# A change to a kernel

A Trainium2 kernel in raw Bass. Each change is traced through the code before it is run; then its result is given, and at the end why.

## The inputs

From the reference program:

~~~python
kernel_name = 'mk_audio_tower_d2_tok_audfeat1024_r4_413e8f'
~~~

The reference program's inputs, by name, type and shape:

~~~text
x: float32 [8, 128, 256]
L0_tok_W: float32 [256, 128]
L0_tok_b: float32 [256]
L0_attn_Wq: float32 [256, 256]
L0_attn_Wk: float32 [256, 256]
L0_attn_Wv: float32 [256, 256]
L0_attn_Wo: float32 [256, 256]
L0_attn_bo: float32 [256]
L0_ffn_gate_w: float32 [8, 256]
L0_ffn_gate_b: float32 [8]
L0_ffn_w1: float32 [8, 256, 1024]
L0_ffn_b1: float32 [8, 1024]
L0_ffn_w2: float32 [8, 1024, 256]
L0_ffn_b2: float32 [8, 256]
L1_attn_ln_gamma: float32 [256]
L1_attn_ln_beta: float32 [256]
L1_attn_Wq: float32 [256, 256]
L1_attn_bq: float32 [256]
L1_attn_Wk: float32 [256, 256]
L1_attn_bk: float32 [256]
L1_attn_Wv: float32 [256, 256]
L1_attn_bv: float32 [256]
L1_attn_Wo: float32 [256, 256]
L1_attn_bo: float32 [256]
L1_attn_mu: float32 [1, 1, 1, 1]
L1_ffn_weight: float32 [256, 256]
L1_ffn_bias: float32 [256]
~~~

## The kernel

This version passes the check below. Parts that the changes do not touch are left out, as marked.

~~~python
from contextlib import ExitStack
import concourse.bass as bass
from concourse import mybir
F32 = mybir.dt.float32
BF16 = mybir.dt.bfloat16
I32 = mybir.dt.int32
U32 = mybir.dt.uint32
U8 = mybir.dt.uint8
U16 = mybir.dt.uint16
ALU = mybir.AluOpType
ACT = mybir.ActivationFunctionType
AX = mybir.AxisListType.X
P = 128
B, C_IN, T = 8, 128, 256
D, HEADS = 256, 16
# ... lines 16 to 18 left out
TOKENS = TILES * P
# ... lines 20 to 22 left out
TOPK = 2
PAIRS = HEADS // 2
MOE_TILES = (TOKENS * TOPK + EXPERTS * (P - 1)) // P
SLOTS = MOE_TILES * P
# ... lines 27 to 37 left out
EARLY = 6
W1_BUFS = 3
EARLY_TILES, EARLY_BATCHES = 8, 5
PREPARED = 112 * 1024
# ... lines 42 to 47 stand in the diff
def wait(eng, sem, count):
    if not (isinstance(count, int) and count <= 0):
        eng.wait_ge(sem, count)
def stages(batch, first, last):
    return not isinstance(batch, int) or first <= batch <= last
# ... lines 53 to 59 left out
def tower_kernel(nc, a, out):
    with ExitStack() as ctx:
        def sb(name, shape, dt):
            return ctx.enter_context(nc.sbuf_tensor(name, shape, dt))
# ... lines 64 to 66 left out
        ident = sb("ident", [P, P], F32)
# ... lines 68 to 75 left out
        tok_b = sb("tok_b", [P, D], F32)
        bo0 = sb("bo0", [P, D], F32)
        bv1 = sb("bv1", [P, D], F32)
        bo1 = sb("bo1", [P, D], F32)
# ... lines 80 to 85 stand in the diff
        iota8 = sb("iota8", [P, EXPERTS], F32)
        w8s = sb("w8s", [P, 4], F32)
        iota_t = sb("iota_t", [P, MOE_TILES], F32)
        cand = sb("cand", [P, 1], I32)
# ... lines 90 to 100 left out
        passed = sb("passed", [P, MOE_TILES], BF16)
# ... lines 102 to 189 left out
        stackq1, stackk1 = [carve([HEADS, T], BF16, 2)], [carve([HEADS, T], BF16, 2)]
        n_xh = carve([QT, D], F32, 4)
        n_xT = carve([DC, T], F32, 4)
        n_qkp = [carve([3, DC, T], BF16, 2) for _ in range(2)]
        n_qkr = [carve([DC, T], F32, 4) for _ in range(2)]
# ... lines 195 to 233 left out
        psum = ctx.enter_context(nc.psum_tensor("psum", [P, 8, 512], F32))
# ... lines 235 to 263 left out
        y_st = [sem(f"y_st{u}") for u in range(2)]
        o_out = [sem(f"o_out{u}") for u in range(2)]
        y_in = [sem(f"y_in{u}") for u in range(2)]
        S = {n: sem(n) for n in names}
        x_in = [sem(f"x_in{u}") for u in range(2)]
        LAST = B - 1
# ... lines 270 to 299 left out
            for e in experts:
                n = eng.value_load(cnt[0:1, e:e + 1], min_val=0, max_val=TOKENS)
                eng.dma_start(xg[bass.ds(n + e * CAP, P), :], zeros[:]).then_inc(S["zfill"], 16)
        EARLY_VALID, EARLY_GRID, EARLY_READ, EARLY_E, EARLY_STEPS = 1, 5, 8, 9, 11
# ... lines 304 to 309 stand in the diff
        ROUNDER = 1.5 * 2.0 ** 20
        W8_STEPS = 11
        SCALE_STEP = 6
        BACK_STEP = SCALE_STEP + 2
# ... lines 314 to 321 left out
        def quantised(dve, link, x, scale, y, e, t):
            link(dve.tensor_scalar(y, x, scale, FP8_MAX, ALU.mult, ALU.min))
            link(dve.tensor_single_scalar(e, y.bitcast(I32), EXPONENT, op=ALU.bitwise_and))
            link(dve.tensor_scalar(e.bitcast(F32), e.bitcast(F32), 2.0 ** -6, ROUNDER, ALU.max, ALU.mult))
            link(dve.scalar_tensor_tensor(out=t, in0=y, scalar=-FP8_MAX, in1=e.bitcast(F32), op0=ALU.max, op1=ALU.add))
        def moe_tiles(iteration):
            for i in range(-3, MOE_TILES):
                iteration(i, i % 2)
        def has(i):
            return 0 <= i < MOE_TILES
# ... lines 332 to 338 left out
        def projected(b, which):
# ... lines 340 to 344 left out
        HALF = HC // 2
        with nc.Block() as block:
            @block.sync
            def _(sp):
# ... lines 349 to 361 left out
                for i, name in enumerate(["L1_attn_Wq", "L1_attn_Wk", "L1_attn_Wv", "L1_attn_Wo"]):
                    sp.dma_start(wraw[:, 4 + i], a[name].rearrange("(j p) i -> p j i", p=P)).then_inc(S["w_in"], 16)
                sp.dma_start(graw[0:EXPERTS, :], a["L0_ffn_gate_w"]).then_inc(S["w_in"], 16)
                sp.dma_start(b1raw[0:EXPERTS, :], a["L0_ffn_b1"]).then_inc(S["w_in"], 16)
                for dst, name in ((bv1, "L1_attn_bv"), (bo1, "L1_attn_bo")):
                    spread_row(dst, name, S["w_in"])
                sp.wait_ge(S["consts"], 15)
                sp.wait_ge(S["set_done"], 1)
                sp.dma_start(xg[TOKENS:TOKENS + P, :], zeros[:]).then_inc(S["zfill"], 16)
                sp.dma_start(stackk[SHIFT_ROW:SHIFT_ROW + 1].rearrange("o u h t -> o (u h t)").rearrange("o (a b) -> o a b", b=P),
                             onesb[0:2 * HEADS * QT, :]).then_inc(S["w_in"], 16)
                with nc.allow_non_contiguous_dma(reason="256 scalars each, one per partition"):
                    sp.dma_start(ffn_b[:], a["L1_ffn_bias"].rearrange("(j p) -> p j", p=P)).then_inc(S["w_in"], 16)
                    for i, name in enumerate(["L1_attn_ln_gamma", "L1_attn_ln_beta", "L1_attn_bq", "L1_attn_bk"]):
                        if i < 2:
                            sp.dma_start(cols[:, i, :], a[name].rearrange("(j p) -> p j", p=P)).then_inc(S["w_in"], 16)
                            continue
                        for j in range(DC):
                            sp.dma_start(cols[:, i, j:j + 1], a[name][j * P:(j + 1) * P].rearrange("(h d o) -> d h o", h=HALVES, o=1)
                                         ).then_inc(S["w_in"], 16)
# ... lines 382 to 386 left out
                def spread(b, u, part, which, done, landed):
                    sp.wait_ge(done, b + 1)
# ... lines 389 to 391 left out
                    stack = (stackq, stackk)[which]
                    for slot in (Q_SLOTS, K_SLOTS)[which][part]:
                        sp.dma_start(stack[DH * slot:DH * (slot + 1), u].rearrange("d h t -> d (h t)"),
                                     qkp[which][:, part].rearrange("p j t -> p (j t)")).then_inc(landed, 16)
                def iteration(b, u, k):
# ... lines 397 to 402 left out
                    if isinstance(b, int) and b == 1:
                        sp.wait_ge(S["wT_mm"], WT_STEPS)
# ... lines 405 to 429 left out
                def spread(b, u, part, which, done, landed):
                    sp.wait_ge(done, b + 1)
                    if part == 0 and which == 0:
                        settled(sp)
                        wait(sp, S["s2_mm"], PAIRS * (b - 1))
                    stack = (stackq1, stackk1)[which]
                    for slot in (Q_SLOTS, K_SLOTS)[which][part]:
                        sp.dma_start(stack[u][DH * slot:DH * (slot + 1)].rearrange("d h t -> d (h t)"),
                                     n_qkp[which][:, part].rearrange("p j t -> p (j t)")).then_inc(landed, 16)
                def tile(i, u):
                    if i == 2:
                        sp.dma_start(w8, a["L1_ffn_weight"].rearrange("(j p) i -> p j i", p=P)).then_inc(S["w8_in"], 16)
                    if i + 3 == EARLY_TILES:
# ... lines 443 to 446 left out
                    if has(i + 3) and i + 3 >= 1:
                        wait(sp, S["tx_mm"], i + 2)
                        load_tile(sp, i + 3)
                        wait(sp, S["l1_hi"], i + 4 - W1_BUFS)
# ... lines 451 to 453 left out
                    if has(i):
                        sp.wait_ge(S["y_ev"], i + 1)
                        sp.dma_start(yg[i * P:(i + 1) * P, :], yt[:, u]).then_inc(y_st[u], 16)
# ... lines 457 to 460 left out
                    if i == 35:
                        spread(0, 0, 1, 0, S["n_qm"], S["n_stkq"])
                        spread(0, 0, 1, 1, S["n_km"], S["n_stkk"])
                    if i == 36:
# ... lines 465 to 471 stand in the diff
                        spread(b + 1, 1 - u, 1, 0, S["n_qm"], S["n_stkq"])
                        spread(b + 1, 1 - u, 1, 1, S["n_km"], S["n_stkk"])
                        spread(b + 1, 1 - u, 2, 0, S["n_ql"], S["n_stkq"])
# ... lines 475 to 482 left out
            def _(pool):
                pool.memset(ident[:], 0.0).then_inc(S["consts"], 1)
                pool.wait_ge(S["consts"], 1)
                pool.affine_select(out=ident[:], in_=ident[:], compare_op=ALU.not_equal, fill=1.0, base=0,
                                   pattern=[[-1, P]], channel_multiplier=1).then_inc(S["consts"], 1)
                pool.memset(half_exp[:], -0.5).then_inc(S["consts"], 1)
                pool.memset(identb[:], 0.0).then_inc(S["consts"], 1)
                pool.memset(causal[:], 0.0).then_inc(S["consts"], 1)
                pool.memset(before[:], 0.0).then_inc(S["consts"], 1)
                pool.memset(onesb[:], 1.0).then_inc(S["consts"], 1)
                pool.memset(ones_row[:], 1.0).then_inc(S["consts"], 1)
                pool.memset(run[:], 0.0).then_inc(S["consts"], 1)
                pool.iota(iota8[:], pattern=[[1, EXPERTS]], base=0, channel_multiplier=0,
                          allow_small_or_imprecise_dtypes=True).then_inc(S["consts"], 1)
                pool.iota(iota_t[:], pattern=[[1, MOE_TILES]], base=0, channel_multiplier=0,
                          allow_small_or_imprecise_dtypes=True).then_inc(S["consts"], 1)
                pool.iota(cand[:], pattern=[[1, 1]], base=0, channel_multiplier=1).then_inc(S["consts"], 1)
                pool.wait_ge(S["consts"], 12)
                pool.affine_select(out=before[:], in_=before[:], compare_op=ALU.is_ge, fill=1.0, base=0,
                                   pattern=[[-1, P]], channel_multiplier=1).then_inc(S["consts"], 1)
                pool.affine_select(out=identb[:], in_=identb[:], compare_op=ALU.not_equal, fill=1.0, base=0,
                                   pattern=[[-1, P]], channel_multiplier=1).then_inc(S["consts"], 1)
                pool.affine_select(out=causal[:], in_=causal[:], compare_op=ALU.is_ge, fill=NEG, base=0,
                                   pattern=[[-1, P]], channel_multiplier=1).then_inc(S["consts"], 1)
# ... lines 507 to 510 left out
                def norm_scale(b, n, got, s_eps, s_rstd):
                    pool.wait_ge(got, QT * (b + 1))
                    settled(pool)
                    pool.tensor_scalar(veps[:, n, :], mv[:, n, :, 1], LN_EPS, None, ALU.add).then_inc(s_eps, 1)
                    pool.wait_ge(s_eps, b + 1)
                    pool.tensor_tensor(rstd[:, n, :], veps[:, n, :], half_exp[:], ALU.pow).then_inc(s_rstd, 1)
                def iteration(b, u, k):
                    if stages(b - 1, 0, LAST):
                        if isinstance(b, int) and b == 1:
                            pool.wait_ge(S["w_in"], LATE_LOADS)
                        pool.wait_ge(S["xh_done"], QT * b)
                        v = h[:, bass.ds((b - 1) * QT, QT), :]
                        pool.tensor_tensor(v, v, bo0[:].rearrange("p (o d) -> p o d", o=1).to_broadcast([P, QT, D]),
                                           ALU.add).then_inc(S["hbo_done"], 1)
# ... lines 525 to 537 left out
                def scale1(b, n, got, s_eps, s_rstd):
                    pool.wait_ge(got, QT * (b + 1))
                    settled(pool)
                    scale, shift = (1.0 + LN1_EPS, LN_EPS * LN1_EPS) if n == 0 else (1.0, LN_EPS)
# ... lines 542 to 547 stand in the diff
                    for u in range(2):
                        pool.wait_ge(y_st[u], 16 * ((done + 1 - u) // 2))
                    wait(pool, S["comb_done"], 4 * b)
                    for c in range(TOPK):
                        for q in range(QT):
                            pool.indirect_dma_start(
                                out=n_y[:, c, q, :], out_offset=None, in_=yg[0:done * P, :],
                                in_offset=bass.IndirectOffsetOnAxis(ap=pos[:, c, b * QT + q:b * QT + q + 1], axis=0)
                            ).then_inc(y_in[b % 2], 16)
                def iteration(b, u, k):
                    if stages(b - 1, 0, LAST):
                        pool.wait_ge(S["n_xh"], QT * b)
# ... lines 560 to 573 stand in the diff
                gather(2)
                all_batches(iteration)
            @block.scalar
            def _(act):
                def weight_copy(n):
# ... lines 579 to 584 left out
                    act.activation(w, src, ACT.Copy, scale=DH ** -0.5 if n % 4 == 0 else 1.0).then_inc(S["wT_done"], 1)
                def late_copies():
                    for n in range(4, 8):
                        weight_copy(n)
                    act.wait_ge(S["wT_mm"], WT_STEPS)
                    act.copy(gate_wT[:].rearrange("p c e -> p (c e)"), psum[:, 5, 0:DC * EXPERTS]).then_inc(S["wT_done"], 1)
                    act.copy(b1T[:].rearrange("p c e -> p (c e)"), psum[:, 5, P:P + HC * EXPERTS]).then_inc(S["wT_done"], 1)
                    act.wait_ge(S["w_in"], LATE_LOADS)
                    act.mul(cols[:, 2, :], cols[:, 2, :], DH ** -0.5).then_inc(S["wT_done"], 1)
                    act.wait_ge(scat[1], 16)
                    act.mul(neg_mu[:], neg_mu[:], -1.0).then_inc(S["wT_done"], 1)
                act.wait_ge(S["wT_mm"], 1)
                act.activation(tok_wT[:], misc[0][:, 0:D], ACT.Copy, scale=0.5).then_inc(S["wT_done"], 1)
# ... lines 598 to 657 left out
                    act.wait_ge(S["ot2_mm"], B)
                    act.wait_ge(S["wo_mm"], LAST)
                    act.copy(oT.rearrange("p c t -> p (c t)"), turned[:, 1, :]).then_inc(S["oT_done"], 1)
                FIRST = (ACT.Exp, ACT.Sigmoid)
# ... lines 662 to 668 stand in the diff
                    for j in range(DC):
                        ins = act.activation(n_qkp[which][:, 0, j], projected(b, which)[:, j * T:(j + 1) * T], ACT.Identity,
                                             bias=cols[:, 2 + which, j:j + 1])
                    ins.then_inc(done, 1)
                def second_part(b, which, got, done):
                    act.wait_ge(got, b + 1)
                    act.copy(n_qkp[which][:, 1], n_qkr[which]).then_inc(done, 1)
                def turned_x(b, c):
                    act.wait_ge(S["n_xT_mm"], b + 1)
                    wait(act, S["n_v_mm"], b)
                    act.activation(n_xT[:, c], side(b)[:, c * T:(c + 1) * T], ACT.Identity,
                                   scale=cols[:, 0, c:c + 1], bias=cols[:, 1, c:c + 1]).then_inc(S["n_xT_done"], 1)
                def tile(i, u):
                    v = 1 - u
                    if has(i + 1):
                        act.wait_ge(S["bias_done"], i + 2)
                        act.wait_ge(S["l1_lo"], i + 2)
                        wait(act, S["l2_mm"], i)
                        for c in range(HALF):
                            ins = act.activation(hidT[:, v, c, :], psum[:, 2 * v, c * P:(c + 1) * P], ACT.Relu,
                                                 bias=b1c[:, v, c:c + 1])
                        ins.then_inc(S["reluA"], 1)
# ... lines 691 to 694 left out
                    if has(i + 2):
                        act.wait_ge(S["tx_mm"], i + 3)
                        wait(act, S["l1_hi"], i + 1)
# ... lines 698 to 712 left out
                    if i == 33:
                        high(0, 1, S["n_k_mm"], S["n_stkk"], S["n_kh"])
                        second_part(0, 0, S["n_qr"], S["n_qm"])
                    if i == 34:
                        second_part(0, 1, S["n_kr"], S["n_km"])
                moe_tiles(tile)
                def iteration(b, u, k):
                    v = 1 - u
                    def pass1(p):
                        if stages(b, 0, LAST):
                            act.wait_ge(S["s1_mm"], PAIRS * b + p + 1)
                            if b == 0 and p == 0:
                                act.wait_ge(S["y_ev"], MOE_TILES)
# ... lines 726 to 741 left out
                    if stages(b + 1, 0, LAST):
                        high(b + 1, 1, S["n_k_mm"], S["n_stkk"], S["n_kh"])
                    if stages(b - 1, 0, LAST):
# ... lines 745 to 755 stand in the diff
                        for p in range(PAIRS):
                            act.wait_ge(S["s2_mm"], PAIRS * b + p + 1)
                            products_made(act, b, p - 4)
# ... lines 759 to 771 left out
                def rounded(b):
# ... lines 773 to 775 left out
                    for j in range(DC):
                        ins = act.activation(f_o[:, b % 2, j], psum[:, 4 + b % 2, j * T:(j + 1) * T], ACT.Identity,
                                             scale=scale_o, bias=ffn_b[:, j:j + 1])
                    ins.then_inc(S["f_o"], 1)
# ... lines 780 to 790 left out
            def _(dve):
# ... lines 792 to 795 left out
                def candidates():
                    dve.wait_ge(S["consts"], 15)
                    dve.tensor_single_scalar(cand_e[:], cand[:], EXPERTS - 1, op=ALU.bitwise_and).then_inc(S["p_const"], 1)
                    dve.wait_ge(S["p_const"], 1)
                    dve.tensor_copy(cand_f[:, 0:1], cand[:]).then_inc(S["p_const"], 1)
                    dve.tensor_copy(cand_f[:, 1:2], cand_e[:]).then_inc(S["p_const"], 1)
                    dve.wait_ge(S["p_const"], 3)
                    dve.tensor_tensor(cand_min[:], cand_f[:, 0:1], cand_f[:, 1:2], ALU.subtract).then_inc(S["p_const"], 1)
                    dve.wait_ge(S["p_const"], 4)
                    dve.tensor_scalar(cand_min[:], cand_min[:], float(P // EXPERTS), None, ALU.mult).then_inc(S["p_const"], 1)
                    dve.wait_ge(S["p_const"], 5)
                    dve.tensor_tensor(cand_sel[:], iota8[:], cand_f[:, 1:2].to_broadcast([P, EXPERTS]), ALU.is_equal
                                      ).then_inc(S["p_const"], 1)
                    dve.tensor_scalar(cand_full[:], cand_min[:], float(P - 1), None, ALU.add).then_inc(S["p_const"], 1)
                    dve.wait_ge(S["p_const"], 7)
                def split_rest(b, which, first, rest):
                    dve.wait_ge(first, b + 1)
                    dve.tensor_tensor(qkr[which], misc[which].rearrange("p (c t) -> p c t", c=DC), qkp[which][:, 0],
                                      ALU.subtract).then_inc(rest, 1)
                def split_last(b, which, second, last):
                    dve.wait_ge(second, b + 1)
                    dve.tensor_tensor(qkp[which][:, 2], qkr[which], qkp[which][:, 1], ALU.subtract).then_inc(last, 1)
# ... lines 818 to 825 left out
                def normalise(b, n, dst, s_rstd, s_out):
                    dve.wait_ge(s_rstd, b + 1)
                    for q in range(QT):
                        dve.tensor_scalar(dst(q), h[:, one(b * QT + q), :], mv[:, n, q, 0:1], rstd[:, n, q:q + 1],
                                          ALU.subtract, ALU.mult).then_inc(s_out, 1)
                GATE_STEPS = 13
                step = [0]
                def link(g, ins):
                    step[0] += 1
                    ins.then_inc(S["g_step"], 1)
                    dve.wait_ge(S["g_step"], g * GATE_STEPS + step[0])
                def gate_logits(g, bank=misc[1]):
# ... lines 838 to 842 left out
                    ins = dve.tensor_tensor(g_l[:], bank[:, 0:QT * EXPERTS].rearrange("p (q e) -> p q e", q=QT),
# ... lines 844 to 846 left out
                    dve.tensor_tensor(g_l[:], g_l[:], over(g_m[:, 0, :], 2, QE), ALU.subtract).then_inc(S["gl_done"], 1)
                def choose_experts(g):
# ... lines 849 to 854 left out
                    for q in range(QT):
                        ins = dve.max(top[:, q, :], g_p[:, q, :])
                    link(g, ins)
                    settled(dve)
                    for q in range(QT):
                        ins = dve.max_index(topi[:, q, :], top[:, q, :], g_p[:, q, :])
# ... lines 861 to 866 left out
                    dve.tensor_tensor(hsum[:], hot2[:, 0], hot2[:, 1], ALU.add).then_inc(S["hsum_done"], 1)
# ... lines 868 to 1029 left out
                def drain_turned():
# ... lines 1031 to 1034 left out
                    for q in range(QT):
                        dve.wait_ge(S["rr_done"], QT * LAST + q + 1)
                        wait(dve, S["ot2_mm"], LAST)
                        dve.tensor_tensor(onat[:, q].rearrange("p (j h d) -> p h j d", j=DC, d=DH),
                                          o1[:, q, :, 0:DH].rearrange("p (h j) d -> p h j d", j=DC),
                                          rr[:, q, :].rearrange("p (h j o) -> p h j o", j=DC, o=1).to_broadcast([P, HALVES, DC, DH]),
                                          ALU.mult).then_inc(S["on_done"], 1)
                def drain_sum():
# ... lines 1043 to 1045 left out
                    dve.tensor_tensor(v, turned[:, 1, :].rearrange("p (q d) -> p q d", q=QT), v, ALU.add).then_inc(S["h1_done"], 1)
# ... lines 1047 to 1059 left out
                def split_rest(b, which, got, rest):
                    dve.wait_ge(got, b + 1)
                    for j in range(DC):
                        ins = dve.scalar_tensor_tensor(out=n_qkr[which][:, j], in0=projected(b, which)[:, j * T:(j + 1) * T],
                                                       scalar=cols[:, 2 + which, j:j + 1], in1=n_qkp[which][:, 0, j],
                                                       op0=ALU.add, op1=ALU.subtract)
                    ins.then_inc(rest, 1)
                def split_last(b, which, second_part, last):
                    dve.wait_ge(second_part, b + 1)
                    dve.tensor_tensor(n_qkp[which][:, 2], n_qkr[which], n_qkp[which][:, 1], ALU.subtract).then_inc(last, 1)
                def multiply(b, u, p):
                    dve.wait_ge(S["f2_done"], PAIRS * b + p + 1)
                    dve.tensor_tensor(first[:, u, p], first[:, u, p], second[:, p % 4], ALU.mult).then_inc(S["prodD"], 1)
                def combine(b):
                    dve.wait_ge(y_in[b % 2], 64 * (b // 2 + 1))
                    for c in range(TOPK):
                        for q in range(QT):
# ... lines 1077 to 1079 left out
                            dve.scalar_tensor_tensor(out=h[:, n, :], in0=n_y[:, c, q, :], scalar=gates[:, n, c:c + 1],
                                                     in1=h[:, n, :], op0=ALU.mult, op1=ALU.add).then_inc(S["comb_done"], 1)
                    dve.wait_ge(S["comb_done"], 4 * (b + 1))
                def norm1(b):
                    wait(dve, S["n_xT_mm"], b)
                    dve.wait_ge(S["n_rstd"], b + 1)
                    for q in range(QT):
                        dve.tensor_scalar(n_xh[:, q:q + 1, :], h[:, one(b * QT + q), :], n_mom[:, 0, q, 0:1],
                                          n_rs[:, 0, q:q + 1], ALU.subtract, ALU.mult).then_inc(S["n_xh"], 1)
# ... lines 1089 to 1091 left out
                def biased_v(b, u):
                    dve.wait_ge(S["n_v_mm"], b + 1)
                    dve.tensor_tensor(n_vaug[:, u, :, :, 0:DH], side(b).rearrange("p (q h d) -> p q h d", q=QT, h=HEADS),
                                      bv1[:].rearrange("p (o h d) -> p o h d", o=1, h=HEADS).to_broadcast([P, QT, HEADS, DH]),
                                      ALU.add).then_inc(S["n_v_done"], 1)
# ... lines 1097 to 1099 left out
                def chain(ins):
                    steps[0] += 1
                    ins.then_inc(S["w8_step"], 1)
                    dve.wait_ge(S["w8_step"], steps[0])
                placed = [0]
                def settle_place(ins):
                    placed[0] += 1
                    ins.then_inc(S["place_step"], 1)
# ... lines 1108 to 1121 left out
                def slot_levels():
                    settle_place(dve.tensor_tensor(slot_b, over(iota8[:], 1, SE), over(slot_f[:, 1], 2, SE), ALU.is_le))
                    settle_place(dve.tensor_tensor(slot_b, slot_b, over(slot_f[:, 0], 2, SE), ALU.add))
                    slots_before(chosen_of[:], slot_s[:, 0])
                def slot_counts():
                    settle_place(dve.tensor_tensor(slot_b, over(iota8[:], 1, SE), over(slot_f[:, 1], 2, SE), ALU.is_lt))
                    settle_place(dve.tensor_tensor(slot_b, slot_b, over(slot_f[:, 0], 2, SE), ALU.add))
                    slots_before(chosen_of[:], slot_s[:, 1])
                    slots_before(tiles_of[:], slot_s[:, 2])
                def tile_slots():
                    kept, total, flag = slot_s[:, 1], slot_s[:, 2], slot_s[:, 0]
                    settle_place(dve.tensor_tensor(flag, flag, kept, ALU.subtract))
                    settle_place(dve.tensor_tensor(total, total, kept, ALU.subtract))
                    settle_place(dve.tensor_scalar(total, total, float(EARLY_TILES), None, ALU.add))
                    settle_place(dve.tensor_tensor(kept, kept, total, ALU.subtract))
                    settle_place(dve.tensor_tensor(kept, kept, flag, ALU.mult))
                    settle_place(dve.tensor_tensor(total, total, kept, ALU.add))
                    settle_place(dve.scalar_tensor_tensor(out=slots, in0=total, scalar=float(P), in1=slot_f[:, 2],
                                                          op0=ALU.mult, op1=ALU.add))
                    assert placed[0] == PLACE_STEPS, placed[0]
# ... lines 1142 to 1145 left out
                def weight_scale():
# ... lines 1147 to 1149 left out
                    chain(dve.reciprocal(w8s[:, 0:1], w8s[:, 1:2]))
                    chain(dve.tensor_scalar(w8s[:, 2:3], w8s[:, 0:1], FP8_MAX, FP8_MAX, ALU.mult, ALU.min))
                    chain(dve.reciprocal(w8s[:, 3:4], w8s[:, 2:3]))
                def weight_rounded():
# ... lines 1154 to 1159 stand in the diff
                        e = expert_of(i + 1)
                        wait(dve, S["reluA"], i)
                        dve.tensor_copy(b1c[:, v, :], b1T[:, :, one(e)].rearrange("p c o -> p (c o)")).then_inc(S["bias_done"], 1)
                        dve.wait_ge(S["bias_done"], i + 2)
                        dve.wait_ge(S["l1_hi"], i + 2)
                        wait(dve, S["l2_mm"], i)
                        for c in range(HALF, HC):
                            ins = dve.tensor_scalar(hidT[:, v, c, :], psum[:, 2 * v + 1, (c - HALF) * P:(c - HALF + 1) * P],
                                                    b1c[:, v, c:c + 1], 0.0, ALU.add, ALU.max)
                        ins.then_inc(S["reluD"], 1)
# ... lines 1170 to 1180 left out
                    if has(i):
                        e = expert_of(i)
                        dve.wait_ge(S["l2_mm"], i + 1)
                        wait(dve, y_st[u], 16 * (i // 2))
                        dve.tensor_tensor(yt[:, u], y_bank, b2r[:, one(e), :].rearrange("p o d -> p (o d)"),
                                          ALU.add).then_inc(S["y_ev"], 1)
# ... lines 1187 to 1193 left out
                        late_valid()
                    if i == 4:
                        late_list()
                    if i == 11:
# ... lines 1198 to 1203 stand in the diff
                        slot_counts()
                    if i == 14:
                        tile_slots()
# ... lines 1207 to 1212 left out
                    if i == 32:
                        split_rest(0, 0, S["n_qh"], S["n_qr"])
                    if i == 33:
                        split_rest(0, 1, S["n_kh"], S["n_kr"])
                        split_last(0, 0, S["n_qm"], S["n_ql"])
                    if i == 34:
                        split_last(0, 1, S["n_km"], S["n_kl"])
# ... lines 1220 to 1234 left out
                def iteration(b, u, k):
# ... lines 1236 to 1238 left out
                    if stages(b - 1, 0, LAST):
# ... lines 1240 to 1244 left out
                        for q in range(QT):
                            dve.wait_ge(S["n_rr"], QT * (b - 1) + q + 1)
                            wait(dve, S["n_ot2"], b - 1)
                            dve.tensor_tensor(n_onat[:, q].rearrange("p (j h d) -> p h j d", j=DC, d=DH),
                                              o1[:, q, :, 0:DH].rearrange("p (h j) d -> p h j d", j=DC),
                                              n_rr[:, q, :].rearrange("p (h j o) -> p h j o", j=DC, o=1).to_broadcast([P, HALVES, DC, DH]),
                                              ALU.mult).then_inc(S["n_on"], 1)
                    if stages(b + 1, 0, LAST):
                        wait(dve, S["n_qm"], b + 1)
# ... lines 1254 to 1263 left out
                    if stages(b - 1, 0, LAST):
# ... lines 1265 to 1267 left out
                        dve.tensor_tensor(hv, misc[0].rearrange("p (q d) -> p q d", q=QT), hv, ALU.add).then_inc(S["n_h3"], 1)
# ... lines 1269 to 1283 left out
                    if stages(b - 1, 0, LAST):
                        dve.wait_ge(S["m_rstd"], b)
                        for q in range(QT):
                            dve.tensor_scalar(x3[:, one((b - 1) * QT + q), :], h[:, one((b - 1) * QT + q), :],
                                              n_mom[:, 1, q, 0:1], n_rs[:, 1, q:q + 1], ALU.subtract,
                                              ALU.mult).then_inc(S["x3_done"], 1)
# ... lines 1290 to 1298 left out
                def settle_scale(ins):
                    q_steps[0] += 1
                    ins.then_inc(S["q_step"], 1)
# ... lines 1302 to 1342 left out
            def _(pe):
# ... lines 1344 to 1383 left out
                def scores_for_max(b, u, p):
# ... lines 1385 to 1391 left out
                    for i in range(2):
                        hd = 2 * p + i
# ... lines 1394 to 1401 left out
                def shifted_scores(b, u, p):
# ... lines 1403 to 1406 left out
                    for i in range(2):
                        hd = 2 * p + i
# ... lines 1409 to 1430 left out
                def iteration(b, u, k):
# ... lines 1432 to 1517 left out
                    if stages(b + 2, 0, LAST):
                        pe.wait_ge(S["ew_done"], b + 3)
                        upto(pe, "qr_done", b + 1)
                        if isinstance(b, int) and b == -2:
                            pe.wait_ge(S["wT_done"], 1)
# ... lines 1523 to 1590 left out
                def late_cands():
                    pe.wait_ge(S["p_step"], GRID_STEP)
                    pe.matmul(plan_cand, onesb[:], passed[:, 0:MOE_TILES - EARLY_TILES], start=True, stop=True
                              ).then_inc(S["plan_mm"], 1)
                def turn(bank, src, done):
                    for c in range(DC):
                        for q in range(QT):
                            mm = pe.transpose(bank[:, c * T + q * P:c * T + (q + 1) * P], src(q, c), ident[:])
                    mm.then_inc(done, 1)
                def project_rows(bank, w, done):
# ... lines 1601 to 1603 left out
                                           start=(c == 0), stop=(c == DC - 1))
                    mm.then_inc(done, 1)
                def project_token_tile(bank, x, w, q):
                    for c in range(DC):
# ... lines 1608 to 1619 stand in the diff
                    products_made(pe, b, 2 * g)
                    products_made(pe, b, 2 * g + 1)
                    if g == 0:
                        pe.wait_ge(S["n_v_done"], b + 1)
                        wait(pe, S["n_on"], QT * b)
                    for kt in range(QT):
                        for i in range(4):
                            mm = pe.matmul(pv_out[32 * i:32 * i + 32, g], n_vaug[:, u, kt, head_of(4 * g + i), :],
                                           first[:, u, 2 * g + i // 2, i % 2, kt * T:(kt + 1) * T],
                                           start=(kt == 0), stop=(kt == QT - 1))
# ... lines 1630 to 1636 left out
                def values(b):
                    pe.wait_ge(S["n_kr"], b + 1)
                    project_token_tile(side(b), n_xT, 2, 0)
                    project_token_tile(side(b), n_xT, 2, 1).then_inc(S["n_v_mm"], 1)
                def first_layer(i, v):
# ... lines 1642 to 1652 left out
                    mm.then_inc(S["l1_hi"], 1)
                def tile(i, u):
# ... lines 1655 to 1676 left out
                    if has(i):
                        if i == W8_TILE + 1:
                            pe.wait_ge(S["w8_step"], 1)
                            pe.transpose(w8_am, w8s[:, 0:1].to_broadcast([P, P]), ident[:]).then_inc(S["w8_mm"], 1)
# ... lines 1681 to 1695 left out
                        wait(pe, S["y_ev"], i)
# ... lines 1697 to 1699 left out
                        mm.then_inc(S["l2_mm"], 1)
# ... lines 1701 to 1722 left out
                def iteration(b, u, k):
                    v = 1 - u
                    def pass1(p):
# ... lines 1726 to 1731 stand in the diff
                            if p < 2:
# ... lines 1733 to 1739 stand in the diff
                    if stages(b - 1, 0, LAST):
                        weigh_values(b - 1, v, 2)
                    pass1(1)
# ... lines 1743 to 1750 left out
                    if stages(b - 1, 0, LAST):
                        pe.wait_ge(S["n_oa"], b)
                        for q in range(QT):
                            for g in range(4):
                                mm = pe.transpose(turned[:, q, g * P:(g + 1) * P], n_oa[:, g, q * P:(q + 1) * P], ident[:])
# ... lines 1756 to 1759 left out
                    if stages(b - 1, 0, LAST):
                        pe.wait_ge(S["n_on"], QT * b)
                        upto(pe, "n_qr", b + 1)
# ... lines 1763 to 1773 left out
                    if stages(b, 0, LAST):
                        for p in range(PAIRS):
                            if p < 2:
# ... lines 1777 to 1783 stand in the diff
                            if p == 6:
                                weigh_values(b, u, 0)
                        weigh_values(b, u, 1)
                all_batches(iteration)
                pe.wait_ge(S["q_step"], 1)
                pe.transpose(psum[:, 0, 0:P], amax_x.to_broadcast([P, P]), ident[:]).then_inc(S["am_mm"], 1)
# ... lines 1790 to 1844 left out
~~~

## The check

Each version is built for the chip and then run in the instruction-level simulator with its race detector on. The run must end, and the outputs must be finite and agree with the reference within bounds. A version can fail by a data race, a semaphore race, a deadlock, NaN or inf, wrong values, a read of memory that it has not written, or a refusal by the build. The simulator fills memory that was never written with NaN and refuses most reads of bytes that still belong to an earlier tile. The race detector takes semaphore waits and drains, with what follows from them, as order. Queue order serves between TensorE's matmuls and transposes, except in the row-tile case below; on another engine it does not order a compute instruction's write after an earlier compute instruction's read, whatever the distance. It also counts as data races, when nothing orders them, two engines on one PSUM bank and 32-partition quadrant, reads included; two matmuls from different row tiles of one tiling mode into one bank and quadrant; and two Pool instructions in which different Q7 cores both read or both write the same 16 partitions, the cores being counted from each operand's start partition. A wait on an engine's compute instruction covers its earlier compute instructions. Most reads of SBUF or PSUM bytes last written under another tensor's name are refused, padding included.

## Change 1, to the kernel above

~~~diff
--- before.py
+++ after.py
@@ -42,6 +42,8 @@
 SLOTS6 = 6
 ROWS = SLOTS6 * DH
 SHIFT_ROW = ROWS
+MU_PARTS = 3
+MU_ROWS = ROWS + MU_PARTS
 Q_SLOTS = ((0, 1, 2), (3, 4), (5,))
 K_SLOTS = ((0, 3, 5), (1, 4), (2,))
 HALVES = HEADS // 2
@@ -80,6 +82,8 @@
         ffn_b = sb("ffn_b", [P, DC], F32)
         cols = sb("cols", [P, 4, DC], F32)
         neg_mu = sb("neg_mu", [P, 1], F32)
+        mu_p = sb("mu_p", [P, 2], BF16)
+        mu_r = sb("mu_r", [P, 3], F32)
         ones_row = sb("ones_row", [1, P], F32)
         onesb = sb("onesb", [P, P], BF16)
         before = sb("before", [P, P], BF16)
@@ -304,6 +308,9 @@
         COUNT_STEP, VALID_STEP, GRID_STEP, TILE_E_STEP = 12, 14, 17, 20
         LATE_LOADS = 17 * 16
         WT_STEPS = 10
+        CONST_STEPS = 7
+        MU_STEPS = CONST_STEPS + 7
+        ROW_CONSTS = 15
         PLAN_STEPS = 22
         PLACE_STEPS = 22
         EXPONENT = 0x7F800000
@@ -465,7 +472,17 @@
                         spread(0, 0, 2, 0, S["n_ql"], S["n_stkq"])
                         spread(0, 0, 2, 1, S["n_kl"], S["n_stkk"])
                 moe_tiles(tile)
+                def mu_rows_copied():
+                    sp.wait_ge(S["l2_mm"], MOE_TILES)
+                    sp.wait_ge(S["y_ev"], MOE_TILES)
+                    for u in range(2):
+                        sp.wait_ge(y_st[u], 16 * ((MOE_TILES + 1 - u) // 2))
+                    sp.wait_ge(S["consts"], ROW_CONSTS + 2)
+                    for stack in (stackq1, stackk1):
+                        sp.dma_start(stack[1][ROWS:MU_ROWS], stack[0][ROWS:MU_ROWS]).then_inc(S["w_in"], 16)
                 def iteration(b, u, k):
+                    if b == 0:
+                        mu_rows_copied()
                     if stages(b + 1, 0, LAST):
                         spread(b + 1, 1 - u, 0, 0, S["n_qh"], S["n_stkq"])
                         spread(b + 1, 1 - u, 0, 1, S["n_kh"], S["n_stkk"])
@@ -542,6 +559,9 @@
                     pool.tensor_scalar(n_veps[:, n, :], n_mom[:, n, :, 1], scale, shift, ALU.mult, ALU.add).then_inc(s_eps, 1)
                     pool.wait_ge(s_eps, b + 1)
                     pool.tensor_tensor(n_rs[:, n, :], n_veps[:, n, :], half_exp[:], ALU.pow).then_inc(s_rstd, 1)
+                def second_part(b, which, got, done):
+                    pool.wait_ge(got, b + 1)
+                    pool.tensor_copy(n_qkp[which][:, 1], n_qkr[which]).then_inc(done, 1)
                 def gather(b):
                     done = min(EARLY_TILES + 2 * EXPERTS, MOE_TILES) if b == 0 else min(2 * EXPERTS * (b + 1), MOE_TILES)
                     pool.wait_ge(S["place_step"], PLACE_STEPS)
@@ -560,14 +580,23 @@
                         v = h[:, bass.ds((b - 1) * QT, QT), :]
                         pool.tensor_tensor(v, v, bo1[:].rearrange("p (o d) -> p o d", o=1).to_broadcast([P, QT, D]),
                                            ALU.add).then_inc(S["n_hbo"], 1)
+                    if stages(b + 1, 1, LAST):
+                        second_part(b + 1, 0, S["n_qr"], S["n_qm"])
+                        second_part(b + 1, 1, S["n_kr"], S["n_km"])
+                    if stages(b + 2, 0, LAST):
+                        scale1(b + 2, 0, S["n_mv"], S["n_eps"], S["n_rstd"])
                     if stages(b + 3, 4, LAST):
                         gather(b + 3)
-                    if stages(b + 2, 0, LAST):
-                        scale1(b + 2, 0, S["n_mv"], S["n_eps"], S["n_rstd"])
                     if b == 0:
                         gather(3)
                     if stages(b - 1, 0, LAST):
                         scale1(b - 1, 1, S["m_mv"], S["m_eps"], S["m_rstd"])
+                pool.wait_ge(S["l1_hi"], EARLY_TILES + 2)
+                pool.memset(stackq1[0][ROWS:P], 1.0).then_inc(S["consts"], 1)
+                pool.wait_ge(S["consts"], ROW_CONSTS + 1)
+                pool.wait_ge(S["p_const"], MU_STEPS)
+                pool.tensor_scalar(stackk1[0][ROWS:P], stackq1[0][ROWS:P], mu_r[ROWS:P, 2:3], None, ALU.mult
+                                   ).then_inc(S["consts"], 1)
                 for b in range(2):
                     gather(b)
                     scale1(b, 0, S["n_mv"], S["n_eps"], S["n_rstd"])
@@ -662,7 +691,7 @@
                 def function(out, in_, f):
                     if f == ACT.Exp:
                         return act.activation(out, in_, ACT.Exp)
-                    return act.activation(out, in_, ACT.Sigmoid, bias=neg_mu[:])
+                    return act.activation(out, in_, ACT.Sigmoid)
                 def high(b, which, got, landed, done):
                     act.wait_ge(got, b + 1)
                     wait(act, landed, 16 * SLOTS6 * b)
@@ -745,11 +774,7 @@
                         act.wait_ge(S["n_ot2"], b)
                         wait(act, S["n_wo"], b - 1)
                         act.copy(n_oT.rearrange("p c t -> p (c t)"), misc[0]).then_inc(S["n_oT"], 1)
-                    if stages(b + 1, 0, LAST):
-                        second_part(b + 1, 0, S["n_qr"], S["n_qm"])
                     pass1(5)
-                    if stages(b + 1, 0, LAST):
-                        second_part(b + 1, 1, S["n_kr"], S["n_km"])
                     pass1(6)
                     pass1(7)
                     if stages(b, 0, LAST):
@@ -1154,6 +1179,23 @@
                     quantised(dve, chain, w8, w8s[:, 2:3], w8, w8e.bitcast(I32), w8)
                     chain(dve.tensor_tensor(w8q, w8, w8e, ALU.subtract))
                     assert steps[0] == W8_STEPS
+                mu_steps = [CONST_STEPS]
+                def mu_link(ins):
+                    mu_steps[0] += 1
+                    ins.then_inc(S["p_const"], 1)
+                    dve.wait_ge(S["p_const"], mu_steps[0])
+                def mu_parts():
+                    dve.wait_ge(S["wT_done"], WT_STEPS + 3)
+                    mu_link(dve.tensor_copy(mu_p[:, 0:1], neg_mu[:]))
+                    mu_link(dve.tensor_tensor(mu_r[:, 0:1], neg_mu[:], mu_p[:, 0:1], ALU.subtract))
+                    mu_link(dve.tensor_copy(mu_p[:, 1:2], mu_r[:, 0:1]))
+                    mu_link(dve.tensor_tensor(mu_r[:, 1:2], mu_r[:, 0:1], mu_p[:, 1:2], ALU.subtract))
+                    mu_link(dve.tensor_tensor(mu_r[:, 2:3], mu_p[:, 0:1], ident[:, ROWS:ROWS + 1], ALU.mult))
+                    mu_link(dve.scalar_tensor_tensor(out=mu_r[:, 2:3], in0=mu_p[:, 1:2], scalar=ident[:, ROWS + 1:ROWS + 2],
+                                                     in1=mu_r[:, 2:3], op0=ALU.mult, op1=ALU.add))
+                    mu_link(dve.scalar_tensor_tensor(out=mu_r[:, 2:3], in0=mu_r[:, 1:2], scalar=ident[:, ROWS + 2:ROWS + 3],
+                                                     in1=mu_r[:, 2:3], op0=ALU.mult, op1=ALU.add))
+                    assert mu_steps[0] == MU_STEPS
                 def tile(i, u):
                     v = 1 - u
                     if has(i + 1):
@@ -1198,6 +1240,8 @@
                         dve.memset(n_vaug[:, :, :, :, DH:32], 1.0).then_inc(S["set_done"], 1)
                         dve.memset(amax[:, 1], 0.0).then_inc(S["set_done"], 1)
                         split_slots()
+                    if i == 7:
+                        mu_parts()
                     if i == 12:
                         slot_levels()
                     if i == 13:
@@ -1608,12 +1652,12 @@
                         mm = pe.matmul(bank[:, q * D:(q + 1) * D], x[:, c, q * P:(q + 1) * P], w1T[:, w, c, :],
                                        start=(c == 0), stop=(c == DC - 1))
                     return mm
-                def scores(b, u, p, done):
+                def scores(b, u, p, done, rows):
                     for i in range(2):
                         hd = 2 * p + i
                         for kt in range(QT):
                             mm = pe.matmul(area[p % 2][:, i, kt * T:(kt + 1) * T],
-                                           stackk1[u][0:ROWS, hd, kt * P:(kt + 1) * P], stackq1[u][0:ROWS, hd, :],
+                                           stackk1[u][0:rows, hd, kt * P:(kt + 1) * P], stackq1[u][0:rows, hd, :],
                                            start=True, stop=True)
                     mm.then_inc(done, 1)
                 def weigh_values(b, u, g):
@@ -1726,6 +1770,9 @@
                         if stages(b, 0, LAST):
                             if b == 0 and p == 0:
                                 pe.wait_ge(S["set_done"], 3)
+                                pe.wait_ge(S["consts"], ROW_CONSTS + 2)
+                            if b == 1 and p == 0:
+                                pe.wait_ge(S["w_in"], LATE_LOADS + 2 * 16)
                             if p == 0:
                                 pe.wait_ge(S["n_stkq"], 16 * SLOTS6 * (b + 1))
                                 pe.wait_ge(S["n_stkk"], 16 * SLOTS6 * (b + 1))
@@ -1733,7 +1780,7 @@
                                 wait(pe, S["f2_done"], PAIRS * b - 1 + p)
                             else:
                                 pe.wait_ge(S["f1_done"], PAIRS * b + p - 1)
-                            scores(b, u, p, S["s1_mm"])
+                            scores(b, u, p, S["s1_mm"], (ROWS, MU_ROWS)[u])
                     if stages(b + 1, 0, LAST):
                         turned_input(b + 1)
                     pass1(0)
@@ -1777,7 +1824,7 @@
                                 pe.wait_ge(S["f1_done"], PAIRS * b + 7 + p)
                             else:
                                 pe.wait_ge(S["f2_done"], PAIRS * b + p - 1)
-                            scores(b, u, p, S["s2_mm"])
+                            scores(b, u, p, S["s2_mm"], (ROWS, MU_ROWS)[v])
                             if 1 <= p <= 5:
                                 idle_product()
                                 idle_product()
~~~

### Trace

1. The hunks in order.
   - Constants: MU_PARTS 3, and MU_ROWS = ROWS + 3. With DH = 256/16 = 16 and SLOTS6 = 6, ROWS = 96 and MU_ROWS = 99.
   - SBUF: `mu_p` [P,2] BF16 and `mu_r` [P,3] F32.
   - Counts: CONST_STEPS 7, MU_STEPS 14, ROW_CONSTS 15.
   - SP: `mu_rows_copied` at b == 0 copies rows 96..98 of stack 0 to stack 1 and raises `w_in`.
   - Pool: new `second_part` for batches 1..7; `scale1(b+2)` moves ahead of `gather(b+3)`; rows 96..127 of both stacks 0 are filled, raising `consts` to 16 and 17.
   - ACT: Sigmoid loses `bias=neg_mu[:]`, and `second_part` leaves the batch loop.
   - DVE: `mu_parts` at tile 7 raises `p_const` to 14.
   - PE: `scores` takes `rows`, and waits are added on `consts` and `w_in`.

2. Does the arithmetic replace the bias? DVE forms p0 = bf16(-mu), r0 = -mu - p0, p1 = bf16(r0), r1 = r0 - p1. Column 2 of `mu_r` is p0·ident[:,96] + p1·ident[:,97] + r1·ident[:,98]: partition 96 holds p0, 97 p1, 98 r1, and the others 0. Pool multiplies the 1.0 rows by that column, so `stackk1[0]` gets p0, p1 and bf16(r1). The extra three contraction rows add 1·p0 + 1·p1 + 1·p2 in FP32. `neg_mu` is already negated by `act.mul(neg_mu[:], neg_mu[:], -1.0)`, so the sign is right. Three bf16 pieces carry about 24 bits.

3. Does the Sigmoid pass get the 99 rows? `FIRST = (ACT.Exp, ACT.Sigmoid)`. Pass 1 uses `(ROWS, MU_ROWS)[u]`: 96 for u = 0 (Exp) and 99 for u = 1 (Sigmoid). Pass 2 uses `[v]`: 99 for u = 0 and 96 for u = 1. This fits FIRST being indexed by u; the body of pass 1 on ACT is left out.

4. Are the `mu_parts` inputs and counts right? The `wT_done` increments printed are one for `tok_wT`, eight weight copies, `gate_wT`, `b1T`, `cols` and `neg_mu`: 13 = WT_STEPS + 3, the last being `neg_mu`. `candidates` ends with `dve.wait_ge(S["p_const"], 7)`, so the new links run 8 to 14 and the assert holds. Each link waits for its own increment, which the same-engine chain needs, since the Trainium skill's VectorE page says the pipeline flush does not make a read after write safe. `ident` is covered by `consts` 15, waited for in `candidates`.

5. `consts`: first memset 1, affine 2, `half_exp` to `cand` 3 to 12, three more affine_selects 15. The new Pool steps are therefore 16 and 17. The memset is followed by `pool.wait_ge(S["consts"], ROW_CONSTS + 1)` before the multiply reads those rows, and `p_const` 14 covers `mu_r`. Start 96 with 32 partitions, SBUF only and a [32,1] FP32 scalar are ordinary operands.

6. Could the Pool cores collide, since these operands start at 96 while most start at 0? The multiply waits for the memset. The next compute step is `scale1(0)`, which calls `settled(pool)` before its tensor_scalar; the helper's body is left out. Before the memset stand layer 0's Pool operations, whose results precede `l1_hi` 10 through the gate and the tiles.

7. Are the bytes of stack 0 free when `l1_hi` reaches EARLY_TILES + 2 = 10? Stack 0 used to be written first near tile 33, in rows 0 to 95. The carve layout in lines 102 to 189 is left out. DVE fills `n_vaug` at tile 11, so part of the layer-1 area is free about then. Tile 9's first layer lies past the 8 early tiles, so late planning must have ended. An overlap with `slot_b` (tiles 12 and 13) cannot be excluded from the print, and none is shown.

8. Stack 1: `mu_rows_copied` waits for `l2_mm` 39, `y_ev` 39 and both `y_st` totals, taking EXPERTS as 8. PE's reads, DVE's reads and the stores from `yt` are thus finished. `consts` 17 covers the source. PE waits for `w_in` LATE_LOADS + 32 at b == 1, the first use of stack 1. Are there exactly 17 earlier loads? Printed: four weights, graw, b1raw, two bias rows, the stackk row, `ffn_b`, two columns and four column halves, which is 16. Pool's layer-0 wait on LATE_LOADS precedes its use of `bo0`, which fits a seventeenth. Could the new increments meet an old LATE_LOADS wait? ACT passed its wait before `wT_done` 13, and SP waits for `consts` 17, which follows from that.

9. Is `b == 1` ever a runtime value? `y_in[b % 2]` indexes a Python list, and `gather` applies Python `min` to b, so layer-1 batches are plain integers and the wait is emitted.

10. `second_part` on Pool, batch 1. It waits for `n_qr` 2 and reads `n_qkr`, then writes `n_qkp[which][:, 1]`. Could batch 0's spread still be reading that slice? `n_qr` 2 follows `n_qh` 2, and `high` has `wait(act, landed, 16 * SLOTS6 * b)` = 96, so all six batch-0 DMAs have landed. The full-count wait is what the Trainium skill's DMA page requires. DVE's `split_last(0)` read is earlier on DVE than the `n_qr` increment. Batch 7 needs 672 on the same chain.

11. Can DVE overwrite `n_qkr` while Pool reads it? `split_last(b)` waits for `n_qm`/`n_km`, Pool's increments, before the next `split_rest`. Two engines now raise `n_qm`: ACT to 1, Pool from 2. Pool's second increment follows `n_qh` 2, which ACT issues after its batch-0 copy, so no different increment meets wait 1.

12. The waits removed from ACT were `n_qr` and `n_kr`. Does a later `high` overwrite part 0 while `split_rest` reads it? Its `landed` wait includes part 2, issued after `n_ql`/`n_kl`, which follow `split_rest`. PE reuses the projected banks after `upto(pe, "n_qr", b + 1)` and `n_kr`. ACT's `n_oT` copy stood before the removed block and never leaned on it.

13. Does the Pool order hang? At b = 0: `n_xh`, `n_qr` 2, `n_kr` 2, then `n_mv`, the gathers. `gather(2)` was issued before the loop, so `combine(2)` can proceed. At b = 3: `second_part(4)` needs `split_rest(4)`, fed by ACT and PE; then `scale1(5)` and `gather(6)` follow `combine(5)`, whose data came from `gather(5)` one trip earlier. At b = 7 neither `second_part` nor `gather` runs, and `scale1(6, 1)` remains. A hang would follow if DVE waited for `n_rstd` of b+2 ahead of `split_rest(b+1)`; those lines are left out and nothing printed shows it. The early Pool waits need only tiles 7 and 9, before any gather is wanted.

14. Weighing: no printed line gives a fault. The riskiest access is Pool's early fill of the carved stack rows, guarded by `pool.wait_ge(S["l1_hi"], EARLY_TILES + 2)`; if its bytes were still live, a data race would be met first. The next risk is the new Pool order. The version is expected to pass.

Verdict before the run: it passes the check (chance of passing: 70 in 100).

### Result

The version failed with a data race.

~~~text
RaceCondition: Serialization hazard (Pool instruction with Q7 core 0 reading SBUF partitions 96-111 then Pool instruction with Q7 core 6 reading SBUF partitions 96-111): the earlier instruction is Pool instruction #97 and engine Pool is only synchronized with Pool instructions through #96 when the current instruction issues; two Q7 cores both reading, or both writing, the same 16 SBUF partitions at the same time can corrupt data and hang the Pool engine (seen on trn2 hardware). Make the Pool engine wait for the earlier instruction's completion before it issues the current one.
Earlier instruction:
I-2050 :  PL TensorScalarPtr wait:S[p_const]>=14 out=[dt.bfloat16@arena_set+7974912:[[82432, 32], [1, 4096]]] in=[dt.bfloat16@arena_set+7970816:[[82432, 32], [1, 4096]], dt.float32@mu_r_set+290:[[3, 32], [1, 1]]] op0=AluOpType.mult reverse0=False op1=AluOpType.bypass reverse1=False apply_transpose=False is_tensor_scalar_addr=False is_scalar_tensor_tensor=False is_tensor_tensor_scan=False negate_second_output=False  update:S[consts]++1
Current instruction:
I-2056 :  PL DMACopy out=[dt.float32@w0T_set:[[2048, 128], [1, 256]]] in=[dt.float32@yg_set:[[256, 3072], [1, 256]], dt.int32@pos_set:[[32, 128], [1, 1]], R[Pool_last_index_2054]] queue=qPoolDynamic mode=Copy oob_is_err=True cce_op=AluOpType.bypass single_packet=False ant_dge_precooked=False  update:S[y_in0]+=16
~~~

## Trying a fix

The earlier instruction, Pool #97, is the new multiply into `stackk1[0][ROWS:P]`; it raises `consts` to 17. Its operands start at partition 96, so Q7 core 0 reads partitions 96-111. The current one is the indirect DMA of `gather(0)`, whose `pos` operand spans 128 partitions from 0, so core 6 reads 96-111. Pool is synchronized only through #96: the waits in `gather` are on `place_step`, `y_st` and `comb_done`, and none follows from the multiply. Step 6 named `scale1(0)` as the next step and passed over this gather. Pool must wait for the multiply's own increment, `consts` 17, before `gather(0)`; one wait ahead of the loop covers all later Pool work. The memset is already covered by `consts` 16, and `second_part` starts at partition 0.

~~~diff
--- before.py
+++ after.py
@@ -598,4 +598,5 @@
                 pool.tensor_scalar(stackk1[0][ROWS:P], stackq1[0][ROWS:P], mu_r[ROWS:P, 2:3], None, ALU.mult
                                    ).then_inc(S["consts"], 1)
+                pool.wait_ge(S["consts"], ROW_CONSTS + 2)
                 for b in range(2):
                     gather(b)
~~~

The wait counts the multiply's completion, so core 0 is finished with partitions 96-111 before core 6 reads them for the gather. The multiply needs only `p_const` 14, raised at tile 7, and raises `consts` to 17 itself, so the wait adds no cycle and changes no total. What remains is that the first fault hid a later one: the carved rows, the new Pool order or the stack 1 copy. Nothing printed shows such a fault. Chance of passing: 82 in 100.

The patched version passed the check.

The run confirms that the added wait removes the reported race, and the check met no second failure; the patched version was not run on a chip. It cures the fault and gives up only overlap of the multiply with the gather.

One statement needs correcting. The multiply does not need "only `p_const` 14": waits on `l1_hi` 10 and `consts` 16 also precede it. Nothing printed makes either depend on a gather, so the added wait still closes no cycle.

## Why change 1 failed

The deciding rule, that two Q7 cores may not both read the same 16 partitions unordered, is in the check and the message. The GPSIMD page of the Trainium skill adds that consecutive Pool instructions are no barrier between cores.

The hazard is real on trn2. However, `gather(0)` waits for 24 stored tiles, so an actual overlap on a chip is unlikely; this was not run on one.

Before the change, no such multiply preceded the gathers.

The trace in hindsight. Step 6 asked the right question but looked only at the next compute step. Reading the loop body from its first line, and counting an indirect DMA's offset read as a Pool access to SBUF, would have led to `pos[:, c, ...]`.

Listing the gather's waits would then have shown that none covers `consts` 17. The printed waits outside Pool for that count are SP's, in `mu_rows_copied` after all 39 tiles, and PE's, before its first scores of batch 0; `gather(0)` waits on nothing that follows from either.

Step 5's "ordinary operands" stopped at legality and left the shifted core map to step 6. Step 14 then said that no printed line gives a fault, although the multiply, the loop and the gather are all printed, and ranked the wrong access as riskiest.

Step 13 also lists a wait on `n_xh` at b = 0, but on Pool that wait stands under `if stages(b - 1, 0, LAST):`, which is false there; the slip does not bear on the failure. The early fill of step 7 and the Pool order of step 13 raised no failure in the patched version's run.

To carry over. When a change adds a Pool compute instruction whose operand does not start at partition 0, map its cores from that start. Then look at the Pool instructions before and after it in which a different core reads the partitions that it reads, or writes those that it writes, an indirect DMA's offset read included. Between each such pair, find a wait that covers the earlier instruction's completion, or a drain.
